# A change to a kernel

A Trainium2 kernel in raw Bass. Each change is traced through the code before it is run; then its result is given, and at the end why.

## The inputs

From the reference program:

~~~python
kernel_name = 'mk_xattn_seq_d4_seqx_r2_28bf42'
~~~

The reference program's inputs, by name, type and shape:

~~~text
x: float32 [4, 1024, 512]
ctx_2048: float32 [4, 64, 1024]
mask_S_fk1: float32 [1024]
mask_S_fk0: float32 [1024]
L0_xattn_wq: float32 [512, 512]
L0_xattn_wk: float32 [1024, 128]
L0_xattn_wv: float32 [1024, 128]
L0_xattn_wo: float32 [512, 512]
L0_xattn_norm_w: float32 [512]
L1_xattn_Wq: float32 [512, 1024]
L1_xattn_Wk: float32 [1024, 1024]
L1_xattn_Wv: float32 [1024, 1024]
L1_xattn_Wo: float32 [1024, 512]
L1_xattn_bo: float32 [512]
L1_xattn_token_indices_A: int32 [2]
L1_xattn_token_indices_B: int32 [2]
L2_xattn_wq: float32 [512, 512]
L2_xattn_wk: float32 [1024, 128]
L2_xattn_wv: float32 [1024, 128]
L2_xattn_wo: float32 [512, 512]
L2_xattn_norm_w: float32 [512]
L3_xattn_Wq: float32 [512, 1024]
L3_xattn_Wk: float32 [1024, 1024]
L3_xattn_Wv: float32 [1024, 1024]
L3_xattn_Wo: float32 [1024, 512]
L3_xattn_bo: float32 [512]
L3_xattn_token_indices_A: int32 [2]
L3_xattn_token_indices_B: int32 [2]
~~~

## The kernel

This version passes the check below. Parts that the changes do not touch are left out, as marked.

~~~python
from contextlib import ExitStack
import numpy as np
import concourse.bass as bass
from concourse import mybir
F32 = mybir.dt.float32
F32R = mybir.dt.float32r
I32 = mybir.dt.int32
ALU = mybir.AluOpType
ACT = mybir.ActivationFunctionType
AX_X = mybir.AxisListType.X
P = 128
BATCH = 4
TOKENS = 1024
D = 512
DC = D // P
KEYS = 64
CTX = 1024
CC = CTX // P
HEADS = 16
KVH = 4
HD_G = D // HEADS
HK = HEADS * KEYS
KC = HK // P
BLK = 512
NBLK = TOKENS // BLK
TT = BLK // P
HALF = 512
HH = HALF // KEYS
STEPS = 8
PAIRS = 2
ITS = PAIRS * BATCH
G_SCALE = float(np.float32(1.0) / np.sqrt(np.float32(HD_G)))
M_SCALE = 0.125
SUPPRESS = 20.0
EPS = 1e-5
AUX = TT * NBLK * KEYS + DC
def bass_cross_attention_stack(nc, xT, ctxT, wkvM, wkvG, wqG, woG, wqM, woM, normw, bo, masks, idx, xs):
    ctx = ExitStack()
    with ctx:
        def sb(name, shape, dt=F32):
            return ctx.enter_context(nc.sbuf_tensor(name, shape, dt))
        def sem(name):
            return ctx.enter_context(nc.semaphore(name))
        sFM = nc.dram_tensor("s_fm", (PAIRS, KC, DC, P, BATCH, P), F32, kind="Internal").ap()
        sFN = nc.dram_tensor("s_fn", (PAIRS, BATCH, KC, P, D), F32, kind="Internal").ap()
        sKG = nc.dram_tensor("s_kg", (PAIRS, BATCH, 2, P, KEYS), F32, kind="Internal").ap()
        sVG = nc.dram_tensor("s_vg", (PAIRS, BATCH, KEYS, P), F32, kind="Internal").ap()
        sAux = nc.dram_tensor("s_aux", (PAIRS, P, AUX), F32, kind="Internal").ap()
# ... lines 49 to 52 left out
        X = [sb(f"x{b}", [P, DC, BLK]) for b in range(NBLK)]
# ... lines 54 to 64 left out
        ring = sb("ring", [P, 4, BLK])
        spare = sb("spare", [P, BLK])
        aux = sb("aux", [P, AUX])
        ident = sb("ident", [P, P])
        small = sb("small", [P, 64])
        tiny = sb("tiny", [P, 8])
        norms = sb("norms", [P, 2 * DC])
        inv = [small[:, 4:8], small[:, 8:12]]
        mhalf = small[:, 12:16]
        hmax = [small[:, 16:24], small[:, 56:64]]
        hsum = [small[:, 24:32], tiny[:, 0:8]]
        rsum = [small[:, 32:40], small[:, 40:48]]
        gscale = small[:, 49:53]
        ones = small[:, 48:49]
        bias = aux[:, 0:TT * NBLK * KEYS].rearrange("p (t k) -> p t k", k=KEYS)
        bout = aux[:, TT * NBLK * KEYS:AUX]
        def bank(name):
            return ctx.enter_context(nc.psum_tensor(name, [P, 512], F32))
        OB = [bank(f"OB{c}") for c in range(4)]
        TB = bank("TB")
        MX = bank("MX")
        SB = [bank(f"SB{i}") for i in range(2)]
        FB = [OB[2], OB[3], TB, MX]
        names = ("ctx_in cx_hi cx_lo w_hi w_lo made taken g_hi kv_hi f_hi f_lo folded ev_a ev_d "
                 "ld_w ws_scaled ws_hi ws_lo c_in c_norm "
                 "c_made c_f c_eq c_m1 c_m2 c_m3 c_both c_sel c_scale bias_a bias_b aux_st zero idented ld_vg "
                 "ld_kg ld_x0 ld_x1 ld_aux stored0 stored1 scores copied biased maxed evac "
                 "exped hsummed summed normed trans prodd pt_hi pt_lo mixed ot_hi ot_lo outd xnew xb_hi xb_lo_p xb_lo_d "
                 "qchunk qd q_hi q_lo x_hi x_lo x_sq rmsd sq_added powd invd fold_hi fa_lo fb_lo").split()
        S = {n: sem("s_" + n) for n in names}
        w_in = [sem(f"s_w_in{i}") for i in range(4)]
        f_in = [sem(f"s_f_in{i}") for i in range(4)]
        f_st = [sem(f"s_f_st{i}") for i in range(2)]
        wg_in = [sem(f"s_wg_in{i}") for i in range(2)]
        g_st = [sem(f"s_g_st{i}") for i in range(PAIRS)]
        ld_ring = [sem(f"s_ld_ring{i}") for i in range(4)]
        block = ctx.enter_context(nc.Block())
        cx = prob[0][:, 0:2, :].rearrange("p a (b n) -> p (a b) n", n=BATCH * KEYS)
        w32 = [prob[1][:, s, :].rearrange("p (c m) -> p c m", c=CC) for s in range(4)]
        wG = X[0][:, :, :].rearrange("p a n -> p (a n)").rearrange("p (s c m) -> p s c m", s=2, c=CC)
        cxhl = xhl[:, :, :, :].rearrange("p s a (b n) -> p s (a b) n", n=BATCH * KEYS)
        flatN = foldN[:, :, :, :].rearrange("p s c n -> p (s c n)")
        whl = [flatN[:, i * 2048:(i + 1) * 2048].rearrange("p (s c m) -> p s c m", s=2, c=CC) for i in range(4)]
        f32 = [X[1][:, i, :] for i in range(4)]
        fhl = [pT[:, i, :, :] for i in range(2)]
        bd = [foldM[:, :, i, 0:HALF] for i in range(2)]
        stK = [xqhl[:, lp, 0, :].rearrange("p (s n) -> p s n", s=2) for lp in range(PAIRS)]
        stV = [pF[:, lp, 0:2 * P].rearrange("p (h n) -> p h n", h=2) for lp in range(PAIRS)]
        kG4 = kG[:, :, :].rearrange("p s (j n) -> p s j n", j=KVH)
        cst = sqsum[:, 0:64]
        idxi = small[:, 56:64].bitcast(I32)
        GROUP = 3
        MASKED = 2 * PAIRS * KC
        AFTER = 3
        EARLY = MASKED - STEPS
        ALL = PAIRS * GROUP + MASKED
        def g_step(lp, i):
            return i if lp == 0 else GROUP + (AFTER + i + 1) + i
        def m_step(n):
            return GROUP + n + min(max(n - AFTER, 0), GROUP)
        def staged(n, o):
            if n % 2 == 0:
                return ring[:, o, :] if n < 8 else X[0][:, o, :]
            if n < EARLY:
                return prob[0][:, 2 + o // 2, (o % 2) * BLK:(o % 2 + 1) * BLK]
            return wraw[:, o, :]
        def pair(n, part, r):
            rows = slice(64 * r, 64 * r + 64)
            return bd[n % 2][rows, part, :].rearrange("p (b h k) -> p b h k", b=BATCH, h=2)[:, :, r, :]
        def t_bank(ph, t):
            return MX if ph in (0, 3) and t % 2 else TB
        def fold_part(i, part):
            if i < 8:
                return foldM[:, part, i % 4, (i // 4) * HALF:(i // 4 + 1) * HALF]
            return foldN[:, part, i - 8, :]
        @block.sync
        def _(sp):
# ... lines 142 to 144 left out
            def w_load(n):
                if n >= 4:
                    sp.wait_ge(S["w_lo"], n - 3)
                sp.dma_start(w32[n % 4], wkvM[n]).then_inc(w_in[n % 4], 16)
            def f_load(n):
                if n >= 4:
                    sp.wait_ge(S["f_lo"], n - 3)
                src = (wqM if n // KC % 2 == 0 else woM)[n // (2 * KC), n % KC]
                sp.dma_start(f32[n % 4], src).then_inc(f_in[n % 4], 16)
            def f_store(n):
                lp, t = n // (2 * KC), n % KC
                for o in range(4):
                    if o < 2:
                        sp.wait_ge(S["ev_a"], 2 * n + o + 1)
                    else:
                        sp.wait_ge(S["ev_d"], 2 * n + o - 1)
                    if n // KC % 2 == 0:
                        sp.dma_start(sFM[lp, t, o].rearrange("p b n -> p (b n)"), staged(n, o)).then_inc(f_st[n % 2], 16)
                    else:
                        sp.dma_start(sFN[lp, o, t], staged(n, o)).then_inc(f_st[n % 2], 16)
            def g_store(lp, i):
                sp.wait_ge(S["taken"], g_step(lp, i) + 1)
                if i == 0:
                    for b in range(BATCH):
                        sp.dma_start(sKG[lp, b].rearrange("s p k -> p s k"),
                                     stK[lp][:, :, b * KEYS:(b + 1) * KEYS].bitcast(F32)).then_inc(g_st[lp], 16)
                else:
                    sp.dma_start(sVG[lp, 2 * (i - 1):2 * i].rearrange("b k n -> (b k) n"),
                                 stV[lp][:, i - 1]).then_inc(g_st[lp], 16)
            def kg_load(it):
                for r in range(4):
                    sp.dma_start(kG4[32 * r:32 * r + 32, :, :, KEYS * r:KEYS * (r + 1)].bitcast(F32),
                                 sKG.rearrange("l b s (j d) k -> (l b) d s j k", d=HD_G)[it]).then_inc(S["ld_kg"], 16)
            def vg_load(it):
                for a in range(2):
                    for odd in range(2):
                        col = HD_G * (2 * odd + a)
                        sp.dma_start(vG[64 * a:64 * a + 64, odd::2, col:col + HD_G],
                                     sVG.rearrange("l b k (g d) -> (l b) k g d", d=HD_G)[it]).then_inc(S["ld_vg"], 16)
# ... lines 184 to 229 left out
            sp.wait_ge(f_st[0], 16 * 64)
            sp.dma_start(X[0][:, :, :], xT[0, 0]).then_inc(S["ld_x0"], 16)
            def body(it, lp, first, last):
                b = it - BATCH * lp
                nxt = (it + 1) // BATCH
                def x_of(blk):
                    return xs[it, blk] if lp else xT[it, blk]
                def ring_load(slot, src, *waits):
                    for name, count in waits:
                        sp.wait_ge(S[name], count)
                    sp.dma_start(ring[:, slot, :], src).then_inc(ld_ring[slot], 16)
                def half(hf, c):
                    return sFM[lp, 4 * hf:4 * hf + 4, c, :, b, :].rearrange("t p n -> p t n")
                def half_load(hf, c, *waits):
                    for name, count in waits:
                        sp.wait_ge(S[name], count)
                    sp.dma_start(ring[:, c, :].rearrange("p (t n) -> p t n", t=4), half(hf, c)).then_inc(ld_ring[c], 16)
                if not first:
                    sp.wait_ge(S["scores"], 32 * it - 16)
                    kg_load(it)
                    for c in range(DC):
# ... lines 251 to 254 left out
                    for c in range(DC):
                        half_load(0, c, ("x_lo", 8 * it + c + 1), ("x_sq", 8 * it + c + 1))
                    sp.wait_ge(S["stored0"], 16 * it)
                    sp.dma_start(X[0][:, :, :], x_of(0)).then_inc(S["ld_x0"], 16)
                    for c in range(DC):
                        ring_load(c, x_of(1)[:, c, :], ("fa_lo", 4 * it + c + 1))
                else:
                    for c in range(DC):
                        half_load(0, c, ("x_lo", c + 5), ("x_sq", c + 5))
                if first:
                    sp.wait_ge(S["aux_st"], 2 * 16)
                else:
                    sp.wait_ge(S["xnew"], 16 * it)
                sp.dma_start(aux[:, :], sAux[lp]).then_inc(S["ld_aux"], 16)
                if not first:
                    sp.wait_ge(S["stored1"], 16 * it)
                sp.dma_start(X[1][:, :, :], x_of(1)).then_inc(S["ld_x1"], 16)
                for c in range(DC):
                    if first:
                        half_load(1, c, ("fa_lo", c + 1))
                    else:
                        half_load(1, c, ("x_lo", 8 * it + c + 5), ("x_sq", 8 * it + c + 5))
                if not last:
# ... lines 278 to 281 left out
            for it in range(ITS):
                body(it, it // BATCH, it == 0, it == ITS - 1)
            sp.wait_ge(S["stored0"], 16 * ITS)
            sp.wait_ge(S["stored1"], 16 * (ITS - 1 + DC))
        @block.tensor
        def _(pe):
            def three(out, a_hi, a_lo, b_hi, b_lo, start, stop):
                pe.matmul(out, a_hi, b_hi, start=start, stop=False)
                pe.matmul(out, a_hi, b_lo, start=False, stop=False)
                return pe.matmul(out, a_lo, b_hi, start=False, stop=stop)
            pe.wait_ge(S["ctx_in"], 16)
            def g_made(lp, i):
# ... lines 294 to 298 left out
                for c in range(CC):
                    if i == 0:
                        last = pe.matmul(OB[step % 2][:, 0:BATCH * KEYS], wG[:, 0, c, :], cx[:, c, :],
                                         start=(c == 0), stop=(c == CC - 1))
                    else:
                        last = pe.matmul(OB[step % 2][:, 0:P], cx[:, c, (i - 1) * P:i * P], wG[:, 1, c, :],
                                         start=(c == 0), stop=(c == CC - 1))
# ... lines 306 to 318 left out
            def folding(n):
# ... lines 320 to 324 left out
                for o in range(4):
                    cut = slice(o * P, (o + 1) * P)
                    if n > 0 and o < 2:
                        pe.wait_ge(S["ev_a"], 2 * n + o - 1)
                    elif n > 0:
                        pe.wait_ge(S["ev_d"], 2 * n + o - 3)
                    if n // KC % 2 == 0:
                        last = three(FB[o][:, :], w[:, 0, cut], w[:, 1, cut], kv[:, 0, :], kv[:, 1, :], True, True)
                    else:
                        last = three(FB[o][:, :], kv[:, 0, cut], kv[:, 1, cut], w[:, 0, :], w[:, 1, :], True, True)
                    last.then_inc(S["folded"], 1)
# ... lines 336 to 345 left out
            def q_bound(it, ph, first):
                k = 4 * it + ph
                a = 2 * it + ph
                for c in range(DC):
                    if ph == 1 and c > 0:
                        if c == DC - 1:
                            mixing(it, 1, 0, first)
                        transposes(it, 1, c - 1, first)
                    elif c == DC - 1 and not first:
                        transposes(it, 0, 0, first)
                        transposes(it, 0, 1, first)
# ... lines 357 to 359 left out
                    for j in range(4):
                        if c == 0 and first:
                            if j == 0:
                                pe.wait_ge(S["taken"], ALL if ph else ALL - STEPS)
                            elif j == 2:
                                pe.wait_ge(S["ev_a"], 2 * MASKED if ph else 2 * EARLY)
                        elif c == 0:
                            pe.wait_ge(S["xnew"], 4 * (k - 2) + j + 1)
                        last = three(OB[j][:, :], wqo[:, 0, c, j * P:(j + 1) * P], wqo[:, 1, c, j * P:(j + 1) * P],
# ... lines 369 to 374 left out
                if ph == 1:
                    pe.wait_ge(S["copied"], 16 * it + 8)
                elif not first:
                    pe.wait_ge(S["biased"], 16 * it)
                for tt in range(TT):
                    last = pe.matmul(SB[1][:, tt:tt + 1], sqsum[:, tt * P:(tt + 1) * P], ones, start=True, stop=True)
                last.then_inc(S["qchunk"], 1)
            def transposes(it, ph, t, first, tail=False):
                k = 4 * it + ph
                pr = prob[(ph - 1) % 2]
                pe.wait_ge(S["normed"], 8 * (k - 1) + 4 * (t // 4) + 4)
                if first and ph == 1 and t == 0:
                    pe.wait_ge(S["ev_d"], 2 * MASKED)
                elif ph == 3 and t == 1:
                    pe.wait_ge(S["ot_lo"], 8 * it + 8)
                elif ph == 0:
                    pe.wait_ge(S["pt_lo"], 16 * it - 8 + max(t - 1, 0))
                elif ph == 3 and t > 1:
                    pe.wait_ge(S["pt_lo"], 16 * it + t - 1)
                elif ph == 1 and t == 0:
                    pe.wait_ge(S["pt_lo"], 16 * it)
                else:
                    pe.wait_ge(S["pt_hi"], 8 * (k - 1) + t)
                out = t_bank(ph, t)
                for tt in range(TT):
                    last = pe.transpose(out[:, tt * P:(tt + 1) * P], pr[:, tt, t * P:(t + 1) * P], ident[:, :])
                last.then_inc(S["trans"], 1)
            def open_out(it, ph, c, tail=False):
                k = 4 * it + ph
                if ph < 2 and not tail:
                    pe.wait_ge(S["q_lo"], 4 * (2 * it + ph) + c + 1)
                else:
                    pe.wait_ge(S["xnew"], 4 * (k - 2) + c + 1)
            def product(it, ph, t, first, tail=False):
# ... lines 409 to 420 left out
            def mixing(it, ph, j, first):
                k = 4 * it + ph
                pe.wait_ge(S["pt_hi"], 8 * (k - 1) + 2 * j + 2)
                if j == 0:
                    pe.wait_ge(S["ld_vg"], 64 * (it + 1))
                if j > 0 or ph == 2:
                    pe.wait_ge(S["ot_lo"], 4 * (2 * it + ph - 1) + j)
                for o in range(2):
                    half = slice(64 * o, 64 * o + 64)
                    last = pe.matmul(MX[half, :], vG[:, 2 * j + o, half], pF[:, o, :], start=True, stop=True)
                last.then_inc(S["mixed"], 1)
            def out_part(it, ph, j, part):
                a = 2 * it + ph - 1
                pe.wait_ge(S["ot_lo"], 4 * a + j + 1)
                if ph == 1 and part == 0:
                    pe.wait_ge(S["ws_lo"], 8 * it + 4 + j + 1)
                for c in (2 * part, 2 * part + 1):
                    if j == 0:
                        open_out(it, ph, c)
                    last = three(OB[c][:, :], wqo[:, 0, j, c * P:(c + 1) * P], wqo[:, 1, j, c * P:(c + 1) * P],
                                 oT[:, 0, j % 2, :], oT[:, 1, j % 2, :], j == 0, j == 3)
                    if j == 3:
                        last.then_inc(S["outd"], 1)
            def scores(it, ph, u, first):
                k = 4 * it + ph
                hf, tt = u // 4, u % 4
                if u >= 2 and ph < 2:
                    pe.wait_ge(S["copied"], 16 * it + 8 * ph + u - 1)
                elif u >= 2:
                    pe.wait_ge(S["biased"], 16 * it + 8 * (ph - 2) + u - 1)
                elif u == 1 and ph < 2:
                    pe.wait_ge(S["rmsd"], 2 * it + ph + 1)
                elif ph == 0 and not first:
                    pe.wait_ge(S["biased"], 16 * it - 1)
                elif ph in (1, 2):
                    pe.wait_ge(S["copied"], 16 * it + 8 * ph - 1 + u)
                elif ph == 3:
                    pe.wait_ge(S["biased"], 16 * it + 7 + u)
                out = SB[u % 2]
                tok = slice(tt * P, (tt + 1) * P)
                if ph < 2:
                    a = 2 * it + ph
                    if u == 0:
                        pe.wait_ge(S["ld_kg"], 64 * (it + 1))
                    for i in range(2):
                        j = 2 * hf + i
                        if tt == 0:
                            pe.wait_ge(S["q_lo"], 4 * a + j + 1)
                        last = three(out[:, i * 256:(i + 1) * 256], qT[:, 0, j, tok], qT[:, 1, j, tok],
                                     kG[:, 0, j * 256:(j + 1) * 256], kG[:, 1, j * 256:(j + 1) * 256], True, True)
                else:
                    e = 2 * it + ph - 2
                    for c in range(DC):
                        if u == 0:
                            pe.wait_ge(S["xb_lo_d" if c // 2 else "xb_lo_p"], 2 * e + c % 2 + 1)
                            pe.wait_ge(S["fa_lo"], 4 * it + c + 1)
                        if u == 4:
                            pe.wait_ge(S["fb_lo"], 12 * it + c + 1)
                        last = three(out[:, :], xhl[:, 0, c, tok], xhl[:, 1, c, tok],
                                     foldM[:, 0, c, hf * HALF:(hf + 1) * HALF], foldM[:, 1, c, hf * HALF:(hf + 1) * HALF],
                                     c == 0, c == DC - 1)
                last.then_inc(S["scores"], 1)
            def grouped_first(it):
                for u in range(STEPS):
                    scores(it, 0, u, True)
                    m_made(EARLY + u)
                    if u > 0:
                        folding(EARLY + u - 1)
                folding(MASKED - 1)
            def grouped_masked(it, tail=False):
                for u in range(STEPS):
                    if u % 2 == 0 and u > 0:
                        transposes(it, 0, u, False, tail)
                        transposes(it, 0, u + 1, False, tail)
                    if u > 0:
                        product(it, 0, u - 1, False, tail)
                    if not tail:
                        scores(it, 0, u, False)
                product(it, 0, KC - 1, False, tail)
            def grouped_grouped(it, first):
                scores(it, 1, 0, first)
                for u in range(1, STEPS - 2):
                    if u % 2 == 0:
                        mixing(it, 1, u // 2, first)
                    transposes(it, 1, u + 2, first)
                    scores(it, 1, u, first)
                    out_part(it, 1, (u - 1) // 2, (u - 1) % 2)
                mixing(it, 1, 3, first)
                scores(it, 1, STEPS - 2, first)
                scores(it, 1, STEPS - 1, first)
                transposes(it, 2, 0, first)
                out_part(it, 1, 3, 0)
                out_part(it, 1, 2, 1)
                out_part(it, 1, 3, 1)
            def masked_grouped(it, first):
                transposes(it, 2, 1, first)
                scores(it, 2, 0, first)
                for u in range(1, STEPS - 1):
                    if u % 2 == 1:
                        mixing(it, 2, u // 2, first)
                    transposes(it, 2, u + 1, first)
                    if u >= 2:
                        out_part(it, 2, (u - 2) // 2, u % 2)
                    scores(it, 2, u, first)
                mixing(it, 2, 3, first)
                out_part(it, 2, 2, 1)
                scores(it, 2, STEPS - 1, first)
                transposes(it, 3, 0, first)
                out_part(it, 2, 3, 0)
                out_part(it, 2, 3, 1)
            def masked_masked(it, first):
                transposes(it, 3, 1, first)
                for s in range(1, STEPS):
                    if s % 2 == 0:
                        transposes(it, 3, s, first)
                        transposes(it, 3, s + 1, first)
                    product(it, 3, s - 1, first)
                    scores(it, 3, s - 1, first)
                product(it, 3, KC - 1, first)
                if it == ITS - 1:
                    transposes(ITS, 0, 0, False, True)
                    transposes(ITS, 0, 1, False, True)
                scores(it, 3, STEPS - 1, first)
            def body(it, first):
                q_bound(it, 0, first)
                if first:
                    grouped_first(it)
                else:
                    grouped_masked(it)
                q_bound(it, 1, first)
                grouped_grouped(it, first)
                masked_grouped(it, first)
                masked_masked(it, first)
# ... lines 554 to 558 left out
        def _(act):
            def w_hi(n):
                act.wait_ge(w_in[n % 4], 16 * (n // 4 + 1))
                if n >= 4:
                    act.wait_ge(S["made"], m_step(n - 4) + 1)
                act.activation(whl[n % 4][:, 0], w32[n % 4], ACT.Copy).then_inc(S["w_hi"], 1)
            def f_hi(n):
                act.wait_ge(f_in[n % 4], 16 * (n // 4 + 1))
                if n >= 2:
                    act.wait_ge(S["folded"], 4 * (n - 1))
                act.activation(fhl[n % 2][:, 0, :], f32[n % 4], ACT.Copy).then_inc(S["f_hi"], 1)
            def kv_hi(n):
                act.wait_ge(S["made"], m_step(n) + 1)
                if n == 0:
                    act.wait_ge(S["zero"], 3)
                if n >= 2:
                    act.wait_ge(S["folded"], 4 * (n - 1))
                for r in range(2):
                    src = OB[m_step(n) % 2][64 * r:64 * r + 64, 0:BATCH * KEYS].rearrange("p (b k) -> p b k", b=BATCH)
                    last = act.activation(pair(n, 0, r), src, ACT.Copy)
                last.then_inc(S["kv_hi"], 1)
            def taken_out(n):
                for o in range(2):
                    act.wait_ge(S["folded"], 4 * n + o + 1)
                    if n >= 2 and o == 0:
                        act.wait_ge(f_st[n % 2], 64 * (n // 2))
                    if n == EARLY + 1 and o == 0:
                        act.wait_ge(S["ws_lo"], DC)
                    act.activation(staged(n, o), FB[o][:, :], ACT.Copy).then_inc(S["ev_a"], 1)
            def x_hi(it, ph, c, first):
                a = 2 * it + ph
                act.wait_ge(ld_ring[c], 16 * (6 * it + (ph + 1 if first else 2 * ph + 1)))
                if not (first and ph == 0 and c < 2):
                    act.wait_ge(S["qchunk"], 4 * a + c - 1)
                act.activation(xqhl[:, 0, c % 2, :], ring[:, c, :], ACT.Copy).then_inc(S["x_hi"], 1)
                if c >= 2:
                    act.wait_ge(S["sq_added"], 3 * a + 1)
                elif not (first and ph == 0):
                    act.wait_ge(S["sq_added"], 3 * a - 1 + c)
                act.activation(xsq[:, c % 2, :], ring[:, c, :], ACT.Square).then_inc(S["x_sq"], 1)
            def ws_hi(it, i):
                c = i % DC
                if i < DC:
                    act.wait_ge(S["ws_scaled"], 4 * it + c + 1)
                else:
                    if c == 0:
                        act.wait_ge(S["ld_w"], 32 * (it + 1))
                    if c < DC - 1:
                        act.wait_ge(S["qchunk"], 4 * (2 * it + 1) + c + 1)
                act.activation(wqo[:, 0, c, :], wraw[:, c, :], ACT.Copy).then_inc(S["ws_hi"], 1)
            def g_hi(lp):
                step = g_step(lp, 0)
                act.wait_ge(S["made"], step + 1)
                act.activation(stK[lp][:, 0], OB[step % 2][:, 0:BATCH * KEYS], ACT.Copy).then_inc(S["g_hi"], 1)
            act.wait_ge(S["ctx_in"], 16)
            for h in range(2):
                act.activation(cxhl[:, 0, 4 * h:4 * h + 4, :], cx[:, 4 * h:4 * h + 4, :], ACT.Copy).then_inc(S["cx_hi"], 1)
            for n in range(2):
                w_hi(n)
            g_hi(0)
            for n in range(2, 4):
                w_hi(n)
            f_hi(0)
            for n in range(EARLY):
                kv_hi(n)
                if n == AFTER:
                    g_hi(1)
                w_hi(n + 4)
                if n > 0:
                    taken_out(n - 1)
                f_hi(n + 1)
                if 12 <= n < 12 + DC:
                    ws_hi(0, n - 12)
                if n == 20:
                    for i in range(PAIRS):
                        act.wait_ge(g_st[i], (BATCH + 2) * 16)
                    act.wait_ge(S["bias_b"], PAIRS)
                    x_hi(0, 0, 0, True)
                    x_hi(0, 0, 1, True)
            taken_out(EARLY - 1)
            def exp(it, ph, u):
                k = 4 * it + ph
                act.wait_ge(S["evac"], 8 * k + u + 1)
                own = prob[ph % 2][:, u % 4, (u // 4) * HALF:(u // 4 + 1) * HALF]
                if ph < 2:
                    if u == 0:
                        act.wait_ge(S["invd"], 2 * it + ph + 1)
                    act.activation(own, own, ACT.Exp, scale=inv[ph][:, u % 4:u % 4 + 1]).then_inc(S["exped"], 1)
                else:
                    act.activation(own, own, ACT.Exp).then_inc(S["exped"], 1)
            def q_hi(a):
                for j in range(4):
                    act.wait_ge(S["qd"], 4 * a + j + 1)
                    act.activation(qT[:, 0, j, :], OB[j][:, :], ACT.Copy).then_inc(S["q_hi"], 1)
            def copied(it, ph, u):
                act.wait_ge(S["scores"], 8 * (4 * it + ph) + u + 1)
                act.activation(prob[ph][:, u % 4, (u // 4) * HALF:(u // 4 + 1) * HALF], SB[u % 2][:, :],
                               ACT.Copy).then_inc(S["copied"], 1)
            def pt_hi(it, ph, t):
                act.wait_ge(S["trans"], 8 * (4 * it + ph - 1) + t + 1)
                if ph in (0, 3) and t in (3, 5, 7):
                    act.wait_ge(S["prodd"], 3 * (2 * it - (ph == 0)) + t // 2)
                to = pT[:, t % 2, 0, :] if ph in (0, 3) else pF[:, t % 2, :]
                act.activation(to, t_bank(ph, t)[:, :], ACT.Copy).then_inc(S["pt_hi"], 1)
            def ot_hi(a, j):
                act.wait_ge(S["mixed"], 4 * a + j + 1)
                act.activation(oT[:, 0, j % 2, :], MX[:, :], ACT.Copy).then_inc(S["ot_hi"], 1)
            def part_hi(it, i, first):
                act.wait_ge(ld_ring[i % 4], 16 * (6 * it + (2 if i < 4 and not first else 3 + i // 4)))
                act.activation(fold_part(i, 0), ring[:, i % 4, :], ACT.Copy).then_inc(S["fold_hi"], 1)
            def xb_hi(it, ph):
                k = 4 * it + ph
                for c in range(DC):
                    act.wait_ge(S["xnew"], 4 * (k - 1) + c + 1)
                    act.activation(xhl[:, 0, c, :], X[ph - 1][:, c, :], ACT.Copy).then_inc(S["xb_hi"], 1)
            def store(it, blk):
                act.wait_ge(S["xnew"], 16 * it + 4 * (3 + blk))
                act.dma_start(xs[it + BATCH, blk], X[blk][:, :, :]).then_inc(S[f"stored{blk}"], 16)
            def body(it, first, last):
# ... lines 678 to 689 left out
                for u in range(STEPS):
# ... lines 691 to 697 left out
                    if first and u == 0:
                        act.wait_ge(f_st[1], 64 * EARLY // 2)
                    copied(it, 0, u)
                    if u > 0:
                        exp(it, 0, u - 1)
# ... lines 703 to 708 left out
                        if u > 0:
                            taken_out(EARLY + u - 1)
                        if EARLY + u + 1 < MASKED:
                            f_hi(EARLY + u + 1)
                exp(it, 0, STEPS - 1)
                if first:
                    taken_out(MASKED - 1)
                x_hi(it, 1, 2, first)
                pt_hi(it, 1, 0)
                ws_hi(it, DC)
                x_hi(it, 1, 3, first)
                pt_hi(it, 1, 1)
                ws_hi(it, DC + 1)
                ot_hi(2 * it, 0)
                pt_hi(it, 1, 2)
                ws_hi(it, DC + 2)
                if not first:
                    store(it - 1, 1)
                q_hi(2 * it + 1)
                copied(it, 1, 0)
                ws_hi(it, DC + 3)
                for u in range(1, STEPS):
                    if u % 2 == 0:
                        ot_hi(2 * it, u // 2)
                    if u + 2 < KC:
                        pt_hi(it, 1, u + 2)
                    copied(it, 1, u)
                    if u == STEPS - 1:
                        pt_hi(it, 2, 0)
                    exp(it, 1, u - 1)
                    if first and 3 <= u < 3 + DC:
                        part_hi(it, u - 3, first)
                xb_hi(it, 1)
                pt_hi(it, 2, 1)
                exp(it, 1, STEPS - 1)
                act.wait_ge(S["scores"], 32 * it + 16)
                for s in range(1, STEPS):
                    if s % 2 == 0:
                        ot_hi(2 * it + 1, s // 2 - 1)
                    if s > 1:
                        pt_hi(it, 2, s)
                    if s <= 2:
                        part_hi(it, 2 + 2 * s, first)
                        part_hi(it, 3 + 2 * s, first)
                    elif s <= 6:
                        part_hi(it, 5 + s, first)
                    if s >= 2:
                        exp(it, 2, s - 2)
                ot_hi(2 * it + 1, 3)
                exp(it, 2, STEPS - 2)
                pt_hi(it, 3, 0)
                exp(it, 2, STEPS - 1)
                act.wait_ge(S["scores"], 32 * it + 24)
                xb_hi(it, 2)
                act.wait_ge(S["outd"], 16 * it + 8)
                pt_hi(it, 3, 1)
                for s in range(1, STEPS):
                    if s >= 2:
                        pt_hi(it, 3, s)
                    if s <= 4:
# ... lines 769 to 782 left out
            for c in range(DC):
                act.wait_ge(S["xnew"], 16 * ITS - 4 + c + 1)
                act.dma_start(xs[ITS - 1 + BATCH, 1, :, c, :], X[1][:, c, :]).then_inc(S["stored1"], 16)
        @block.vector
        def _(dve):
            def lo_part(out, psum, hi):
                return dve.tensor_tensor(out, psum, hi.bitcast(F32), ALU.subtract)
# ... lines 790 to 798 left out
            def w_lo(n):
                dve.wait_ge(S["w_hi"], n + 1)
                lo_part(whl[n % 4][:, 1], w32[n % 4], whl[n % 4][:, 0]).then_inc(S["w_lo"], 1)
            def f_lo(n):
                dve.wait_ge(S["f_hi"], n + 1)
                lo_part(fhl[n % 2][:, 1, :], f32[n % 4], fhl[n % 2][:, 0, :]).then_inc(S["f_lo"], 1)
            def g_out(lp, i):
                bank = OB[g_step(lp, i) % 2]
                if i == 0:
                    dve.wait_ge(S["g_hi"], lp + 1)
                    lo_part(stK[lp][:, 1], bank[:, 0:BATCH * KEYS], stK[lp][:, 0]).then_inc(S["taken"], 1)
                else:
                    dve.wait_ge(S["made"], g_step(lp, i) + 1)
                    dve.tensor_copy(stV[lp][:, i - 1], bank[:, 0:P]).then_inc(S["taken"], 1)
            def kv_lo(n):
                dve.wait_ge(S["kv_hi"], n + 1)
                for r in range(2):
                    src = OB[m_step(n) % 2][64 * r:64 * r + 64, 0:BATCH * KEYS].rearrange("p (b k) -> p b k", b=BATCH)
                    last = lo_part(pair(n, 1, r), src, pair(n, 0, r))
                last.then_inc(S["taken"], 1)
            def taken_out(n):
                for o in range(2, 4):
                    dve.wait_ge(S["folded"], 4 * n + o + 1)
                    if n >= 2 and o == 2:
                        dve.wait_ge(f_st[n % 2], 64 * (n // 2))
                    if n == EARLY + 1 and o == 2:
                        dve.wait_ge(S["ws_lo"], DC)
                    dve.tensor_copy(staged(n, o), FB[o][:, :]).then_inc(S["ev_d"], 1)
# ... lines 827 to 844 left out
                f_lo(n + 1)
            taken_out(EARLY - 1)
            def pt_lo(it, ph, t):
                dve.wait_ge(S["pt_hi"], 8 * (4 * it + ph - 1) + t + 1)
                lo_part(pT[:, t % 2, 1, :], t_bank(ph, t)[:, :], pT[:, t % 2, 0, :]).then_inc(S["pt_lo"], 1)
            def ot_lo(a, j):
                dve.wait_ge(S["ot_hi"], 4 * a + j + 1)
                lo_part(oT[:, 1, j % 2, :], MX[:, :], oT[:, 0, j % 2, :]).then_inc(S["ot_lo"], 1)
            def part_lo(it, i):
                dve.wait_ge(S["fold_hi"], 16 * it + i + 1)
                lo_part(fold_part(i, 1), ring[:, i % 4, :], fold_part(i, 0)).then_inc(S["fa_lo"], 1)
            def q_lo(it, ph):
                a = 2 * it + ph
                for j in range(4):
                    if j == 3:
                        dve.wait_ge(S["qchunk"], 4 * a + 4)
                        dve.tensor_scalar(inv[ph], SB[1][:, 0:TT], 1.0 / D, EPS, ALU.mult, ALU.add
                                          ).then_inc(S["rmsd"], 1)
                    dve.wait_ge(S["q_hi"], 4 * a + j + 1)
                    lo_part(qT[:, 1, j, :], OB[j][:, :], qT[:, 0, j, :]).then_inc(S["q_lo"], 1)
            def evac(it, ph, u, first):
                k = 4 * it + ph
                own = prob[ph % 2][:, u % 4, (u // 4) * HALF:(u // 4 + 1) * HALF].rearrange("p (h k) -> p h k", k=KEYS)
                bank = SB[u % 2][:, :].rearrange("p (h k) -> p h k", k=KEYS)
                if ph < 2:
                    dve.wait_ge(S["copied"], 16 * it + 8 * ph + u + 1)
                    if not (first and ph == 0 and u < 2):
                        dve.wait_ge(S["evac"], 8 * k + u - 1)
                    dve.reduce_max(hmax[u % 2], own, AX_X).then_inc(S["maxed"], 1)
                    return
                dve.wait_ge(S["scores"], 8 * k + u + 1)
                if ph == 2 and u == 0:
                    dve.wait_ge(S["ld_aux"], 16 * (it + 1))
                row = bias[:, (ph - 2) * TT + u % 4, :].unsqueeze(1).broadcast_to([P, HH, KEYS])
                dve.scalar_tensor_tensor(out=own, in0=bank, scalar=M_SCALE, in1=row, op0=ALU.mult, op1=ALU.add
                                         ).then_inc(S["biased"], 1)
                dve.wait_ge(S["biased"], 16 * it + 8 * (ph - 2) + u + 1)
                dve.wait_ge(S["evac"], 8 * k + u - 1)
                dve.reduce_max(hmax[u % 2], own, AX_X).then_inc(S["maxed"], 1)
                dve.wait_ge(S["maxed"], 8 * k + u + 1)
                dve.tensor_tensor(own, own, hmax[u % 2].unsqueeze(2).broadcast_to([P, HH, KEYS]), ALU.subtract
                                  ).then_inc(S["evac"], 1)
            def sums(it, ph, u, first):
                k = 4 * it + ph
                dve.wait_ge(S["exped"], 8 * k + u + 1)
                own = prob[ph % 2][:, u % 4, (u // 4) * HALF:(u // 4 + 1) * HALF].rearrange("p (h k) -> p h k", k=KEYS)
                if not (first and ph == 0 and u < 2):
                    dve.wait_ge(S["summed"], 8 * k + u - 1)
                dve.reduce_sum(hsum[u % 2], own, AX_X).then_inc(S["hsummed"], 1)
                dve.wait_ge(S["hsummed"], 8 * k + u + 1)
                if not (first and ph == 0 and u < 2):
                    dve.wait_ge(S["normed"], 8 * k + u - 1)
                dve.reciprocal(rsum[u % 2], hsum[u % 2]).then_inc(S["summed"], 1)
            def xnew(it, ph):
                k = 4 * it + ph
                blk = (ph - 1) % 2
                for c in range(DC):
                    dve.wait_ge(S["outd"], 4 * (k - 1) + c + 1)
                    if ph in (1, 2):
                        if c == 0:
                            dve.wait_ge(S[f"ld_x{blk}"], 16 * (it + 1))
                        dve.tensor_tensor(X[blk][:, c, :], OB[c][:, :], X[blk][:, c, :], ALU.add).then_inc(S["xnew"], 1)
                    else:
                        dve.scalar_tensor_tensor(out=X[blk][:, c, :], in0=OB[c][:, :], scalar=bout[:, c:c + 1],
                                                 in1=X[blk][:, c, :], op0=ALU.add, op1=ALU.add).then_inc(S["xnew"], 1)
            def xb_lo(it, ph):
                for c in (2, 3):
                    dve.wait_ge(S["xb_hi"], 4 * (2 * it + ph - 1) + c + 1)
                    lo_part(xhl[:, 1, c, :], X[ph - 1][:, c, :], xhl[:, 0, c, :]).then_inc(S["xb_lo_d"], 1)
            def body(it, first):
                if not first:
                    pt_lo(it, 0, 0)
                    pt_lo(it, 0, 1)
                q_lo(it, 0)
                for u in range(STEPS):
                    if not first and u >= 2:
                        pt_lo(it, 0, u)
                    if not first and u == STEPS - 1:
                        xnew(it, 0)
                    evac(it, 0, u, first)
                    if u > 0:
                        sums(it, 0, u - 1, first)
                    if not first and u < 4:
                        part_lo(it, u)
                    if first:
                        kv_lo(EARLY + u)
                        if EARLY + u + 4 < MASKED:
                            w_lo(EARLY + u + 4)
                        if u > 0:
                            taken_out(EARLY + u - 1)
                        if EARLY + u + 1 < MASKED:
                            f_lo(EARLY + u + 1)
                if first:
                    taken_out(MASKED - 1)
                sums(it, 0, STEPS - 1, first)
                ot_lo(2 * it, 0)
                q_lo(it, 1)
                evac(it, 1, 0, first)
                for u in range(1, STEPS):
                    if u % 2 == 0:
                        ot_lo(2 * it, u // 2)
                    evac(it, 1, u, first)
                    if u < STEPS - 1:
                        sums(it, 1, u - 1, first)
                    if first and 3 <= u < 3 + DC:
                        part_lo(it, u - 3)
                xnew(it, 1)
                xb_lo(it, 1)
                sums(it, 1, STEPS - 2, first)
                evac(it, 2, 0, first)
                ot_lo(2 * it + 1, 0)
                sums(it, 1, STEPS - 1, first)
                for s in range(2, STEPS):
                    if s > 2 and s % 2 == 0:
                        ot_lo(2 * it + 1, s // 2 - 1)
                    evac(it, 2, s - 1, first)
                    sums(it, 2, s - 2, first)
                ot_lo(2 * it + 1, 3)
                evac(it, 2, STEPS - 1, first)
                pt_lo(it, 3, 0)
                xnew(it, 2)
                xb_lo(it, 2)
                pt_lo(it, 3, 1)
                sums(it, 2, STEPS - 2, first)
                sums(it, 2, STEPS - 1, first)
                for s in range(1, STEPS):
                    if s >= 2:
                        pt_lo(it, 3, s)
                    evac(it, 3, s - 1, first)
                    if s >= 2:
                        sums(it, 3, s - 2, first)
                xnew(it, 3)
                if it == ITS - 1:
                    pt_lo(ITS, 0, 0)
                    pt_lo(ITS, 0, 1)
                evac(it, 3, STEPS - 1, first)
                sums(it, 3, STEPS - 2, first)
                sums(it, 3, STEPS - 1, first)
            for it in range(ITS):
                body(it, it == 0)
# ... lines 985 to 988 left out
        def _(pool):
# ... lines 990 to 996 left out
            def ws_scale(it, c, lp):
                if c == 0:
                    pool.wait_ge(S["ld_w"], 32 * it + 16)
                pool.tensor_tensor(wraw[:, c, :], wraw[:, c, :],
                                   norms[:, 4 * lp + c:4 * lp + c + 1].broadcast_to([P, D]), ALU.mult
                                   ).then_inc(S["ws_scaled"], 1)
            def ws_lo(it, i):
                c = i % DC
                pool.wait_ge(S["ws_hi"], 8 * it + i + 1)
                pool.tensor_tensor(wqo[:, 1, c, :], wraw[:, c, :], wqo[:, 0, c, :].bitcast(F32), ALU.subtract
                                   ).then_inc(S["ws_lo"], 1)
# ... lines 1008 to 1066 left out
            pool.wait_ge(S["idented"], 4)
            def less_max(it, ph, u):
                own = prob[ph % 2][:, u % 4, (u // 4) * HALF:(u // 4 + 1) * HALF].rearrange("p (h k) -> p h k", k=KEYS)
                pool.wait_ge(S["maxed"], 8 * (4 * it + ph) + u + 1)
                pool.tensor_tensor(own, own, hmax[u % 2].unsqueeze(2).broadcast_to([P, HH, KEYS]), ALU.subtract
                                   ).then_inc(S["evac"], 1)
            def norm(it, ph, u):
                own = prob[ph % 2][:, u % 4, (u // 4) * HALF:(u // 4 + 1) * HALF].rearrange("p (h k) -> p h k", k=KEYS)
                pool.wait_ge(S["summed"], 8 * (4 * it + ph) + u + 1)
                pool.tensor_tensor(own, own, rsum[u % 2].unsqueeze(2).broadcast_to([P, HH, KEYS]), ALU.mult
                                   ).then_inc(S["normed"], 1)
            def x_lo(it, ph, c, first):
# ... lines 1079 to 1087 left out
                if c == 1:
                    if not (first and ph == 0):
                        pool.wait_ge(S["qchunk"], 4 * a)
                    pool.tensor_tensor(sqsum[:, :], xsq[:, 0, :], xsq[:, 1, :], ALU.add).then_inc(S["sq_added"], 1)
                else:
                    pool.wait_ge(S["sq_added"], 3 * a + c - 1)
                    pool.tensor_tensor(sqsum[:, :], sqsum[:, :], xsq[:, c % 2, :], ALU.add).then_inc(S["sq_added"], 1)
            def part_lo(it, i):
                pool.wait_ge(S["fold_hi"], 16 * it + i + 1)
                pool.tensor_tensor(fold_part(i, 1), ring[:, i % 4, :], fold_part(i, 0).bitcast(F32), ALU.subtract
                                   ).then_inc(S["fb_lo"], 1)
            def xb_lo(it, ph):
                for c in (0, 1):
                    pool.wait_ge(S["xb_hi"], 4 * (2 * it + ph - 1) + c + 1)
                    pool.tensor_tensor(xhl[:, 1, c, :], X[ph - 1][:, c, :], xhl[:, 0, c, :].bitcast(F32),
                                       ALU.subtract).then_inc(S["xb_lo_p"], 1)
            def inverse(it, ph):
                a = 2 * it + ph
                pool.wait_ge(S["rmsd"], a + 1)
                pool.tensor_tensor(inv[ph], inv[ph], mhalf, ALU.pow).then_inc(S["powd"], 1)
                pool.wait_ge(S["powd"], a + 2)
                pool.tensor_tensor(inv[ph], inv[ph], gscale, ALU.mult).then_inc(S["invd"], 1)
            def body(it, first, nxt):
                x_lo(it, 0, 0, first)
                x_lo(it, 0, 1, first)
                if not first:
                    norm(it - 1, 3, STEPS - 3)
                x_lo(it, 0, 2, first)
                x_lo(it, 0, 3, first)
                if not first:
                    norm(it - 1, 3, STEPS - 2)
                    norm(it - 1, 3, STEPS - 1)
                inverse(it, 0)
                for u in range(STEPS):
                    if u == STEPS - 1:
                        x_lo(it, 1, 0, first)
                        x_lo(it, 1, 1, first)
                    less_max(it, 0, u)
                    if u > 0:
                        norm(it, 0, u - 1)
                x_lo(it, 1, 2, first)
                norm(it, 0, STEPS - 1)
                x_lo(it, 1, 3, first)
                for i in range(DC - 1):
                    ws_lo(it, DC + i)
                inverse(it, 1)
                for u in range(STEPS):
                    less_max(it, 1, u)
                    if 0 < u < STEPS - 1:
                        norm(it, 1, u - 1)
                    if u == 0:
                        ws_lo(it, 2 * DC - 1)
                xb_lo(it, 1)
                norm(it, 1, STEPS - 2)
                norm(it, 1, STEPS - 1)
                for u in range(STEPS - 2):
                    if u < 2:
                        part_lo(it, 4 + 2 * u)
                        part_lo(it, 5 + 2 * u)
                    else:
                        part_lo(it, 6 + u)
                        if nxt is not None:
                            ws_scale(it + 1, u - 2, nxt)
                    norm(it, 2, u)
                xb_lo(it, 2)
                norm(it, 2, STEPS - 2)
                norm(it, 2, STEPS - 1)
                for u in range(STEPS - 2):
                    if u < 4:
                        part_lo(it, 12 + u)
                    if u >= 2 and nxt is not None:
                        ws_lo(it + 1, u - 2)
                    if u < STEPS - 3:
                        norm(it, 3, u)
            for it in range(ITS):
                body(it, it == 0, None if it == ITS - 1 else (it + 1) // BATCH)
            norm(ITS - 1, 3, STEPS - 3)
            norm(ITS - 1, 3, STEPS - 2)
            norm(ITS - 1, 3, STEPS - 1)
def _chunked(w):
    return w.reshape(-1, P, w.shape[1]).transpose(1, 0, 2)
def kernel(**inputs):
# ... lines 1170 to 1192 left out
    for name, a in data.items():
        a = _np.ascontiguousarray(a)
        arrays[f"in_{name}_dram"] = a
        args.append(nc.dram_tensor(f"in_{name}_dram", a.shape, _mybir.dt.from_np(a.dtype), kind="ExternalInput").ap())
    shape = (ITS + BATCH, NBLK, P, DC, BLK)
    args.append(nc.dram_tensor("out_0_dram", shape, _mybir.dt.float32, kind="ExternalOutput").ap())
# ... lines 1199 to 1203 left out
~~~

## The check

Each version is built for the chip and then run in the instruction-level simulator with its race detector on. The run must end, and the outputs must be finite and agree with the reference within bounds. A version can fail by a data race, a semaphore race, a deadlock, NaN or inf, wrong values, a read of memory that it has not written, or a refusal by the build. The simulator fills memory that was never written with NaN and refuses most reads of bytes that still belong to an earlier tile.

## Change 1, to the kernel above

~~~diff
--- before.py
+++ after.py
@@ -507,13 +507,13 @@
                     out_part(it, 1, (u - 1) // 2, (u - 1) % 2)
                 mixing(it, 1, 3, first)
                 scores(it, 1, STEPS - 2, first)
-                scores(it, 1, STEPS - 1, first)
                 transposes(it, 2, 0, first)
                 out_part(it, 1, 3, 0)
                 out_part(it, 1, 2, 1)
                 out_part(it, 1, 3, 1)
             def masked_grouped(it, first):
                 transposes(it, 2, 1, first)
+                scores(it, 1, STEPS - 1, first)
                 scores(it, 2, 0, first)
                 for u in range(1, STEPS - 1):
                     if u % 2 == 1:
@@ -732,13 +732,15 @@
                         ot_hi(2 * it, u // 2)
                     if u + 2 < KC:
                         pt_hi(it, 1, u + 2)
-                    copied(it, 1, u)
-                    if u == STEPS - 1:
+                    if u < STEPS - 1:
+                        copied(it, 1, u)
+                    else:
                         pt_hi(it, 2, 0)
                     exp(it, 1, u - 1)
                     if first and 3 <= u < 3 + DC:
                         part_hi(it, u - 3, first)
                 xb_hi(it, 1)
+                copied(it, 1, STEPS - 1)
                 pt_hi(it, 2, 1)
                 exp(it, 1, STEPS - 1)
                 act.wait_ge(S["scores"], 32 * it + 16)
@@ -940,16 +942,16 @@
                 ot_lo(2 * it, 0)
                 q_lo(it, 1)
                 evac(it, 1, 0, first)
-                for u in range(1, STEPS):
+                for u in range(1, STEPS - 1):
                     if u % 2 == 0:
                         ot_lo(2 * it, u // 2)
                     evac(it, 1, u, first)
-                    if u < STEPS - 1:
-                        sums(it, 1, u - 1, first)
+                    sums(it, 1, u - 1, first)
                     if first and 3 <= u < 3 + DC:
                         part_lo(it, u - 3)
                 xnew(it, 1)
                 xb_lo(it, 1)
+                evac(it, 1, STEPS - 1, first)
                 sums(it, 1, STEPS - 2, first)
                 evac(it, 2, 0, first)
                 ot_lo(2 * it + 1, 0)
@@ -1131,13 +1133,14 @@
                 for i in range(DC - 1):
                     ws_lo(it, DC + i)
                 inverse(it, 1)
-                for u in range(STEPS):
+                for u in range(STEPS - 1):
                     less_max(it, 1, u)
-                    if 0 < u < STEPS - 1:
+                    if u > 0:
                         norm(it, 1, u - 1)
                     if u == 0:
                         ws_lo(it, 2 * DC - 1)
                 xb_lo(it, 1)
+                less_max(it, 1, STEPS - 1)
                 norm(it, 1, STEPS - 2)
                 norm(it, 1, STEPS - 1)
                 for u in range(STEPS - 2):
~~~

### Trace

1. Hunks in order.
 - PE, `grouped_grouped`/`masked_grouped`: `scores(it, 1, STEPS - 1)` moves behind `transposes(it, 2, 0)`, three `out_part` calls and `transposes(it, 2, 1)`. It touches SB[1], TB, OB and the semaphores `scores`, `copied`, `trans`, `outd`.
 - ACT: `copied(it, 1, 7)` moves from before `pt_hi(it, 2, 0)` to after `xb_hi(it, 1)`. It touches SB[1], prob[1] and `copied`.
 - DVE: `evac(it, 1, 7)` moves behind `xnew(it, 1)` and `xb_lo(it, 1)`. It touches hmax[1] and `maxed`.
 - Pool: `less_max(it, 1, 7)` moves behind `xb_lo(it, 1)`. It touches prob[1] and `evac`.

2. PE move: is SB[1] free? For u = 7, ph = 1 the wait is `copied >= 16*it + 8*ph + u - 1` = 16it+14, so `copied(1,5)` has read SB[1]. The next call, `scores(it, 2, 0)`, waits `copied >= 16*it + 8*ph - 1 + u` = 16it+15, which is `copied(1,6)` and frees SB[0]. `scores(2,1)` waits 16it+16, which is `copied(1,7)`. The counts hold in the new order, and `scores` still counts 1,7 before 2,0.

3. Can PE stick before `scores(1,7)`? `transposes(2,0)` waits `normed >= 8*(4it+1)+4`, which is norm(1,3), issued by Pool at u = 4. It also waits `pt_hi >= 8*(4it+1)`, and `pt_hi(1,7)` is issued by ACT at u = 5. `transposes(2,1)` needs `pt_hi(2,0)`, which ACT issues at u = 7, now without needing `scores(1,7)`. `out_part(1,3,*)` needs `ot_lo(2it,3)`, which DVE issues at u = 6, still inside `range(1, STEPS - 1)`. No cycle appears.

4. ACT order: at u = 7 come `pt_hi(2,0)` and `exp(1,6)`, which needs `evac` = 8(4it+1)+7 from `less_max(1,6)`. That call is Pool's u = 6, inside the shortened loop. Then `xb_hi(1)` waits `xnew`, which DVE produces from `outd`; PE issues those `outd` matmuls ahead of `scores(1,7)`. Then `copied(1,7)` waits `scores >= 8*(4it+1)+8`. All of this advances.

5. DVE order: evac(1,1..6) with sums(1,0..5), then `xnew(1)`, `xb_lo(1)`, `evac(1,7)`, `sums(1,6)`, `evac(2,0)`. The first-trip `part_lo` calls use u = 3..6 and all remain. `evac(1,7)` waits `copied >= 16it+16` and `evac >= 8k+6`, so `less_max(1,5)` has finished with hmax[1]. `sums(1,6)` waits `exped >= 8k+7` and `normed >= 8k+5`, which is norm(1,4). These counts are met.

6. Pool order: less_max(1,0..6) and norm(1,0..5), then `xb_lo(1)` on `xb_hi`, then `less_max(1,7)` on `maxed >= 8k+8`, then norm(1,6) and norm(1,7). The old condition `0 < u < STEPS - 1` gave norm(1,0..5) as well, so no norm is lost. Pool too makes progress, so a hang is ruled out on the printed lines.

7. Does any semaphore in the moved code have two producers? `maxed` is incremented by DVE only, and `copied` by ACT only. `evac` has two: Pool's `less_max` for ph 0 and 1, and the closing `tensor_tensor` of DVE's `evac` for ph 2 and 3. The counted waits on it are sound only if the eighth Pool increment of phase 1 precedes the first DVE increment of phase 2.

8. What ordered those two before? Pool ran `less_max(1,7)` and then `xb_lo(1)`. `scores(2,0)` waits `S["xb_lo_p"]` up to 2e+2, and DVE's `evac(2,0)` waits `dve.wait_ge(S["scores"], 8 * k + u + 1)`. The chain was less_max(1,7), xb_lo_p, scores(2,0), evac(2,0), along Pool's queue. After the change `xb_lo(1)` stands ahead of `less_max(1,7)`, so `xb_lo_p` says nothing about it.

9. Does another wait replace that link? The waits on DVE up to the increment of `evac(2,0)` that matter here, with k = 4it+2, are these.
 - `scores >= 8k+1`. PE's `scores(2,0)` depends on `copied` 16it+15, `xb_lo_p`, `xb_lo_d` and `fa_lo`. Its queue predecessors depend on `normed` up to norm(1,3), `pt_hi(2,0)` and `ot_lo`. None follows `less_max(1,7)`.
 - `ld_aux`, which follows `aux_st` or the previous trip's `xnew`.
 - `evac >= 8*k + u - 1` = 8k-1 = 8(4it+1)+7. That is only `less_max(1,6)`, one short of the needed increment.
 - `biased` and `maxed` are DVE's own increments.
 - The earlier `sums(1,6)` reaches `exp(1,6)` and norm(1,4) only.
 - `sums(1,7)`, which does depend on `exp(1,7)`, stands after `evac(2,0)`.

 Nothing orders DVE's increment after Pool's.

10. Numbers for it = 0: phase 1 counts `evac` from 8 to 16. After `less_max(1,6)` it is 15. DVE issues `evac(1,7)` (maxed = 16), two `sums(1,6)` instructions and `evac(2,0)`, whose last instruction increments `evac`. Pool's `less_max(1,7)` may begin once maxed is 16 and may be unfinished. `exp(1,7)` on ACT waits `evac >= 8*5... ` — corrected: k = 1, so the wait is 8·1+7+1 = 16. Either increment can satisfy it. If DVE's arrives first, ACT takes Exp of prob[1][:, 3, 512:1024] while Pool is still subtracting the maximum there.

11. Likelihood: with ordinary durations Pool's subtraction probably ends before DVE's several instructions, so the numbers may come out right. The order is not enforced, however. The Trainium skill says in its architecture page that engines run in parallel and synchronize only through semaphores. The unordered pair recurs in every trip from it = 0.

12. Remaining places: prob[0], written by `evac(2,0)`, was last read by transposes(1,*), which precede `scores(2,0)` on PE. xhl, written by `xb_hi(1)`, was last read in the preceding trip's phase 3 (on the first trip its context alias belongs to set-up), long before `xnew(1)`. hmax[0] is freed by `less_max(1,6)`. The left-out part of `body` does not sit between the lines traced.

13. Weighing: deadlock, bank reuse and stale operands all closed. One fault stands: `evac` receives unordered increments from Pool and DVE, and the wait of `exp(1,7)` at 8k+8 can be met by either. The possible data conflict on prob[1] follows from that ambiguous wait. The forecast is a semaphore race on `evac`, first met in the first trip at the boundary from phase 1 to phase 2.

Verdict before the run: it fails with a semaphore race (chance of passing: 8 in 100).

### Result

The version failed with a semaphore race.

~~~text
SemaphoreRace: DVE (I-14530) increments semaphore 145:s_evac from 16 to 17 and is not ordered after Activation (I-11619)'s wait for it >= 16, which can be met by Pool (I-18317) (incremented it to 16) and also by this update: on hardware the wait may pass after either.
~~~

## Trying a fix

Steps 9 and 10 found this: Pool's 16 is `less_max(0, 1, 7)`, DVE's 17 is `evac(0, 2, 0)`, and Activation waits in `exp(0, 1, 7)`. DVE's own wait for 8k-1 = 15 must become 8k = 16; waiting there keeps the moved calls in place.

~~~diff
--- before.py
+++ after.py
@@ -882,5 +882,5 @@
                                          ).then_inc(S["biased"], 1)
                 dve.wait_ge(S["biased"], 16 * it + 8 * (ph - 2) + u + 1)
-                dve.wait_ge(S["evac"], 8 * k + u - 1)
+                dve.wait_ge(S["evac"], 8 * k + max(u - 1, 0))
                 dve.reduce_max(hmax[u % 2], own, AX_X).then_inc(S["maxed"], 1)
                 dve.wait_ge(S["maxed"], 8 * k + u + 1)
~~~

DVE's closing increment in `evac(it, 2, 0)` now follows the Pool increment that `exp(it, 1, 7)` counts. Pool needs only `maxed` from `evac(it, 1, 7)` and `xb_hi`, both fed by earlier DVE work, so no cycle arises. In phase 3 the stricter count is met by DVE's own eight increments. The remaining risk is an alias in the left-out allocations: `xb_hi` no longer follows `scores(it, 1, 7)`. That is likely harmless, so passing is expected. Chance of passing: 88 in 100.

The patched version passed the check.

The pass confirms the cure: DVE's first phase 2 increment now follows Pool's eighth of phase 1; the patched version was not run on a chip. The `reduce_max` of `evac(2, 0)` loses its overlap with that subtract, and the first wait of phase 3 asks for one increment more than it needs. "must become 8k" is too strong: a wait before the closing subtract would do. "needs only" omits norm(1,5)'s `summed`. The alias was a guess at left-out lines.

## Why change 1 failed

The message reports a wait that an uncounted update can also meet. Such an increment is safe only when it is ordered after the wait, or after the increments that the wait counts; DVE's was ordered after neither. Before the change, Pool's queue order and the wait of `scores(2, 0)` on `xb_lo_p` protected these lines. A chip is exposed too, because the architecture page of the Trainium skill says engines synchronize only through semaphores: ACT could exponentiate prob[1] while Pool still subtracts (not run).

The trace in hindsight. The forecast was right, and by the right cause. Steps 8 to 10 decided it, and recounted they hold; the "8*5" in step 10 was corrected on the spot. Step 11's "probably ends before" is a guess about durations; the run's order agrees with it, but no chip run shows it. Step 12's remark on left-out `body` lines carried no weight. The patched version keeps the new order with no hang, race or wrong value reported, which bears out the closings of steps 2 to 6 in the simulator.

To carry over. When an instruction that increments a semaphore shared by two engines moves behind another on its queue, check whether the second engine's next increment was ordered only through that other instruction, and recount the waits that either increment can meet.
